# A change to a kernel

A Trainium2 kernel in raw Bass. Each change is traced through the code before it is run; then its result is given, and at the end why.

## The inputs

The reference program's inputs, by name, type and shape:

~~~text
L0_attn_x: float32 [8, 512, 128]
L0_attn_Wq: float32 [128, 128]
L0_attn_bq: float32 [128]
L0_attn_Wdown: float32 [128, 32]
L0_attn_bdown: float32 [32]
L0_attn_Wup: float32 [32, 256]
L0_attn_bup: float32 [256]
L0_attn_Wout: float32 [128, 128]
L0_attn_bout: float32 [128]
L0_ffn_w_gate: int32 [384, 128]
L0_ffn_w_up: int32 [384, 128]
L0_ffn_w_down: int32 [128, 384]
L1_attn_hormone_vectors: float32 [2, 64]
L1_attn_norm_w: float32 [128]
L1_attn_in_proj_w: float32 [128, 512]
L1_attn_conv_w: float32 [256, 4]
L1_attn_conv_b: float32 [256]
L1_attn_x_proj_w: float32 [256, 96]
L1_attn_dt_proj_w: float32 [64, 256]
L1_attn_dt_proj_b: float32 [256]
L1_attn_A_log: float32 [256, 16]
L1_attn_D: float32 [256]
L1_attn_out_proj_w: float32 [256, 128]
L1_ffn_Wg: float32 [128, 8]
L1_ffn_Ws1: float32 [128, 256]
L1_ffn_Ws3: float32 [128, 256]
L1_ffn_Ws2: float32 [256, 128]
L1_ffn_We1: float32 [8, 128, 256]
L1_ffn_We3: float32 [8, 128, 256]
L1_ffn_We2: float32 [8, 256, 128]
~~~

## The kernel

This version passes the check below. Parts that the changes do not touch are left out, as marked.

~~~python
from contextlib import ExitStack
import numpy as np
import concourse.bass as bass
from concourse import mybir
F32 = mybir.dt.float32
BF16 = mybir.dt.bfloat16
I32 = mybir.dt.int32
U32 = mybir.dt.uint32
ALU = mybir.AluOpType
ACT = mybir.ActivationFunctionType
AX = mybir.AxisListType
B, T, D = 8, 512, 128
# ... lines 13 to 15 left out
LAT = 32
FF0 = 384
FT0 = FF0 // 128
DI, N = 256, 16
ST = DI // 128
GROUPS = DI * N // 128
NH = N // 2
DH2 = 128 // NH
CONV = 4
# ... lines 25 to 36 left out
    def __init__(self, sem, per, by=1):
        self.sem, self.per, self.by = sem, per, by
        self.start = 2 * per * by
    def at(self, b, n=None):
        n = self.per if n is None else n
        return (b + 1) * (self.per * self.by) + n * self.by
def constants():
# ... lines 44 to 50 left out
    rope = np.ascontiguousarray(np.stack([cos[q_dim] * scale, sin[q_dim] * scale, cos, sin], 1)).astype(np.float32)
    ident = np.eye(128, dtype=np.float32)
# ... lines 53 to 61 left out
    sum_d = np.zeros((128, 2, 32), np.float32)
    for i in range(2):
        sum_d[part, i, i * H + part // DH] = 1
    sum_g = np.zeros((128, 4, 32), np.float32)
    for i in range(4):
        sum_g[part, i, i * DH + part % DH] = 1
    sum_e = np.zeros((128, 64), np.float32)
    for d in range(DH):
        sum_e[part, part // H * DH + d] = 1
# ... lines 71 to 76 left out
    return {
        "c_rope": rope,
        "c_ident": ident,
        "c_spread": spread.reshape(96, 2, 128),
        "c_gather": gather,
        "c_sum_d": sum_d,
        "c_sum_g": sum_g,
        "c_sum_e": sum_e,
# ... lines 85 to 88 left out
def program(nc, io, out):
    with ExitStack() as ctx:
        def sem(name):
            return ctx.enter_context(nc.semaphore(name))
        def sb(name, shape, dt=F32):
            return ctx.enter_context(nc.sbuf_tensor(name, shape, dt))
        def internal(name, shape):
            return nc.dram_tensor(name, shape, F32, kind="Internal").ap()
        ident = sb("ident", [128, 128])
        norm_w = sb("norm_w", [128, 1])
        win = sb("win", [128, 2 * DI])
        wx = sb("wx", [128, ST, RDT + 2 * N])
        wdt = sb("wdt", [RDT, DI])
        wo1 = sb("wo1", [128, ST, D])
# ... lines 103 to 109 left out
        w_loaded = sem("w_loaded")
        layer1_loads = [(win[:], io["win"]), (wx[:], io["wx"]), (wdt[:], io["wdt"]), (wo1[:], io["wo1"]), (vecs[:], io["vecs"]),
                        (a_log[:], io["a_log"]), (gather[:], io["c_gather"]), (shared_w[:], io["wmoe"][E])]
        moe = dict(
            slots=sb("slots", [128, B * TT, D + 1]), second=sb("second", [128, 2, GT]),
            position=sb("position", [128, 2, 2, GT], U32), tile_expert=sb("tile_expert", [128, 2, NTILE], I32),
            rows=[internal(f"moe_rows{i}", (NPAIR * 512, D + 1)) for i in range(2)],
            sums=[internal(f"moe_sums{i}", (NTILE * 256, D)) for i in range(2)],
            xr=internal("moe_xr", (B, 128, TT, D)), xt=internal("moe_xt", (B, 128, T)), ht=internal("moe_ht", (B, 128, T)))
# ... lines 119 to 121 left out
        first = dict(
            spread=sb("spread", [96, 2, 128], BF16), a_neg=sb("a_neg", [128, GROUPS]), wtap=sb("wtap", [128, CONV, DI]),
            ht=sb("y_ht", [128, 2, CONV - 1 + T]), ur=sb("ur", [128, ST, T]), u0=sb("u0", [128, ST, T]))
        begin = dict(begun=sem("begun"), negated=sem("negated"), tapped=sem("tapped"))
        w = dict(win=win, wx=wx, wdt=wdt, wo1=wo1, conv_b=conv_b, dt_b=dt_b, d_skip=d_skip, a_log=a_log, gather=gather, shared=shared_w)
        banks = {n: ctx.enter_context(nc.psum_tensor(n, shape, F32)) for n, shape in
                 (("p_s_du", [128, 2, T]), ("p_k_misc", [128, T]), ("p_acc_o", [128, T]), ("p_a_gu", [128, 2, T]),
                  ("p_eb_y_acc", [128, 2, T]))}
        with ExitStack() as left, ExitStack() as right:
            zero = layer0(nc, ctx, left, right, io, moe, ident, norm_w[:, 0:1], w_loaded, layer1_loads, hold, first, w, banks, begin)
        with ExitStack() as left, ExitStack() as right:
            one = layer1(nc, ctx, left, right, io, moe, out, ident, w_loaded, len(layer1_loads), hold, first, w, banks, begin,
# ... lines 134 to 165 left out
def layer0(nc, outer, left, right, io, moe, ident, norm_w, w_loaded, layer1_loads, hold, first, w, banks, begin):
    def sb(name, shape, dt=F32):
        return left.enter_context(nc.sbuf_tensor(name, shape, dt))
    def early(name, shape, dt=F32):
        return right.enter_context(nc.sbuf_tensor(name, shape, dt, side="right"))
    def count(name, per, by=1):
        return Count(outer.enter_context(nc.semaphore(name)), per, by)
    NX, NT, NV, NP = 4, 3, 3, 8
    position, tile_expert, rows, second = moe["position"], moe["tile_expert"], moe["slots"], moe["second"]
    wq = early("wq", [128, 2, 128])
    wdown = early("wdown", [128, LAT])
    wup = early("wup", [LAT + 1, 3, 128])
    stats = sb("stats", [128, TT, 6])
    x1 = sb("x1", [128, 2, TT, D])
# ... lines 180 to 186 left out
    xnr = sb("xnr", [128, TT, D])
    xr = sb("xr0", [128, TT, D])
# ... lines 189 to 209 left out
    wout = sb("wout", [128, D])
    bq = sb("bq", [128, 2])
    bdown = sb("bdown", [LAT, 1])
    bout = sb("bout", [128, D])
    rope = early("rope", [128, 4, T])
    sum_d = early("sum_d", [128, 2, 32])
    sum_g = sb("sum_g", [128, 4, 32])
    sum_e = sb("sum_e", [128, 64])
# ... lines 218 to 220 left out
    wd = sb("wd", [128, FT0, D])
# ... lines 222 to 224 left out
    xn = early("xn", [128, TT, D])
# ... lines 226 to 238 left out
    value_prod = sb("value_prod", [128, NP, T])
    rden = sb("rden", [128, T])
    attn = sb("attn", [128, T])
    hid = sb("hid", [128, FT0, T])
    x = sb("x", [128, NX, TT, D])
    zeros = sb("zeros", [128, 4 * (D + 1)])
    prefer = route_c[:, 0:E]
    ramp = route_c[:, E:E + GT]
    up_to = route_c[:, E + GT:E + GT + E * E].rearrange("p (a b) -> p a b", a=E)
    tile_ramp = route_c[:, E + GT + E * E:]
    wg_i = qb[:, 0, 0, 0:FF0].bitcast(I32)
    wu_i = qb[:, 0, 1, 0:FF0].bitcast(I32)
    wd_i = qb[:, 0, 2, 0:FT0 * D].bitcast(I32)
    over_d_f = qb[0:96, 0, 3, 0:256]
    not_below_f = qb[:, 0, 3, 256:384]
    spread_f = qb[0:96, 1, 0, 0:256]
# ... lines 255 to 265 stand in the diff
    n_small = len(small_loads) + 1
    MADE = 5
    made = outer.enter_context(nc.semaphore("made"))
    x_in = [count(f"x_in{i}", 1, 16) for i in range(NX)]
    ln_stats = count("ln_stats", 2)
    ln_var = count("ln_var", 1)
    ln_rstd = count("ln_rstd", 1)
    ln_shift = count("ln_shift", 1)
    ln_done = count("ln_done", 1)
    xt_full = count("xt_full", 1)
    xt_copied = count("xt_copied", 1)
    lat_full = count("lat_full", 1)
    lat_copied = count("lat_copied", 1)
    q_full = count("q_full", 4)
    v_full = count("v_full", 1)
    v_copied = count("v_copied", 1)
    turned = count("turned", 6)
    rq_out = count("rq_out", 1, 16)
    qb_in = [count(f"qb_in{i}", 1, 16) for i in range(4)]
    products = count("products", 4)
# ... lines 286 to 298 left out
    rden_done = count("rden_done", 1)
# ... lines 300 to 320 left out
    ht2_out = count("ht2_out", 1, 16)
    eg_done = count("eg_done", 1)
    route = count("route0", 32)
    ranked = count("ranked", 1)
    sent = [outer.enter_context(nc.semaphore(f"sent{i}")) for i in range(2)]
    second_set = count("second_set", 1)
    zeroed = outer.enter_context(nc.semaphore("zeroed"))
    x_d = io["x"].rearrange("b (t p) d -> b p t d", p=128)
    rq_d = nc.dram_tensor("rq_rows", (4, DH, 4, T), F32, kind="Internal").ap()
    def start(eng, mine):
        for c in mine:
            eng.sem_inc(c.sem, c.start)
    def head(n):
        e, c = divmod(n, 4)
        h = 4 * c + e
        return e, c, h // 8, h % 8 // 2, h % 2
    def sync(sp):
# ... lines 338 to 347 stand in the diff
            sp.wait_ge(turned.sem, turned.at(b, 3))
            hold(sp)
            for into in qb_in:
                sp.wait_ge(into.sem, into.at(b - 1))
                hold(sp)
            sp.dma_start(rq_d.rearrange("i d c t -> (i d c) t"), rq[:]).then_inc(rq_out.sem, 16)
            sp.wait_ge(rq_out.sem, rq_out.at(b))
            hold(sp)
            if b == 1:
                sp.wait_ge(setup, SETUP)
                hold(sp)
            for i in range(4):
                sp.wait_ge(products.sem, products.at(b - 1, i + 1))
                hold(sp)
                rows = rq_d[i].rearrange("d c t -> d (c t)").unsqueeze(0).to_broadcast([H, DH, 4 * T])
                sp.dma_start(qb[:, i].rearrange("p c t -> p (c t)"), rows).then_inc(qb_in[i].sem, 16)
        def stack_parts(b):
# ... lines 365 to 368 left out
                hold(sp)
                for c in range(4):
                    sp.dma_start(stack[32 * i:32 * i + 32, :, c], ex_part[32 * c:32 * c + 32, i]).then_inc(stacked.sem, 16)
        def load(b):
            sp.dma_start(x[:, -b % NX], x_d[b - 1]).then_inc(x_in[(b - 1) % NX].sem, 16)
        def store_pre(b):
            for ready, out_sem, to, tile in ((xr_done, xr_out, moe["xr"], xr), (xt2_copied, xt2_out, moe["xt"], xt2),
                                            (ht2_copied, ht2_out, moe["ht"], ht2)):
                sp.wait_ge(ready.sem, ready.at(b))
                hold(sp)
                sp.dma_start(to[b - 1], tile[:]).then_inc(out_sem.sem, 16)
        def clear(i):
            sp.wait_ge(made, MADE)
            hold(sp)
            for grp in range(2):
                to = moe["rows"][grp][CLEAR * i:CLEAR * i + CLEAR].rearrange("(p a r) c -> p a (r c)", p=128, r=4)
                sp.dma_start(to, zeros[:].unsqueeze(1).to_broadcast([128, CLEAR // 512, 4 * (D + 1)])).then_inc(zeroed, 16)
# ... lines 386 to 394 stand in the diff
                if b == B - 1:
                    for n in (1, 2):
                        sp.wait_ge(ht2_out.sem, ht2_out.at(n))
                        hold(sp)
# ... lines 399 to 404 stand in the diff
                    load(b + 3)
                if b == B:
                    sp.wait_ge(scored.sem, scored.at(B))
                    hold(sp)
                    sp.wait_ge(xt2_out.sem, xt2_out.at(2))
                    hold(sp)
                    layer1["load_xt"](1)
                    layer1["load_xt"](2)
                    layer1["store_bc"](1)
                    layer1["repeat_bc"](1, 0)
                if b == B + 1:
                    for s in range(ST):
                        layer1["store_dt"](1, s)
                    layer1["load_steps"](1, 0)
                    for i in range(3):
                        layer1["stack"](1, 0, i)
                    layer1["load_steps"](1, 1)
# ... lines 422 to 431 left out
    def gpsimd(pool):
        start(pool, [ln_rstd, rest1, part3, pre_root, xr_done, second_set, biased])
        def begin_sets():
# ... lines 435 to 440 left out
            nc.gpsimd.memset(ht[:, :, 0:CONV - 1], 0.0).then_inc(made, 1)
# ... lines 442 to 453 left out
        def add_bias(b):
            if b == 1:
                pool.wait_ge(loaded0, 16 * n_small)
            pool.wait_ge(ln_done.sem, ln_done.at(b))
            nc.gpsimd.tensor_tensor(x[:, -b % NX], x[:, -b % NX], bout[:].unsqueeze(1).to_broadcast([128, TT, D]), ALU.add)\
# ... lines 459 to 462 left out
        def residual(b):
            pool.wait_ge(pre_done.sem, pre_done.at(b, 1))
            pool.wait_ge(xr_out.sem, xr_out.at(b - 1))
            nc.gpsimd.tensor_tensor(xr[:], x1[:, b % 2], rows[:, TT * (b - 1):TT * b, 0:D], ALU.add).then_inc(xr_done.sem, 1)
        def send(kk, tiles):
# ... lines 468 to 472 left out
            if kk == 1 and tiles[0] == 0:
                pool.wait_ge(sent[0], 16 * GT)
                nc.gpsimd.tensor_copy(rows[:, 0:GT, D], second[:, 0]).then_inc(second_set.sem, 1)
# ... lines 476 to 514 left out
    def scalar(act):
        start(act, [ln_done, pre_done, xt_copied, lat_copied, v_copied, sc_copied, exp_done, part1, part2, gated, xt2_copied, ht2_copied, eg_done])
        def normalize(b):
            act.wait_ge(ln_shift.sem, ln_shift.at(b))
            act.wait_ge(xt_full.sem, xt_full.at(b - 1))
            for t in range(TT):
                ins = nc.scalar.activation(xn[:, t], x[:, -b % NX, t], ACT.Identity, bias=below[:, t:t + 1], scale=rstd[:, t:t + 1])
            ins.then_inc(ln_done.sem, 1)
        def pre_normalize(b):
            act.wait_ge(pre_shift.sem, pre_shift.at(b, 2))
            for t in range(TT):
                ins = nc.scalar.activation(rows[:, TT * (b - 1) + t, 0:D], x1[:, b % 2, t], ACT.Identity, bias=below2[:, 0, t:t + 1],
# ... lines 527 to 536 left out
        def copy_latent(b):
            act.wait_ge(lat_full.sem, lat_full.at(b))
            nc.scalar.activation(lat[0:LAT], p_a0[0:LAT], ACT.Identity, bias=bdown[:, 0:1]).then_inc(lat_copied.sem, 1)
# ... lines 540 to 559 left out
            nc.scalar.activation(ex_part[:, 1], ex_rest[:], ACT.Copy).then_inc(part2.sem, 1)
        def gate(b, f):
            act.wait_ge(gate_full.sem, gate_full.at(b, f + 1))
            if f == 0:
                act.wait_ge(acc_full.sem, acc_full.at(b - 1))
            nc.scalar.activation(hid[:, f], p_s[:, 0] if f < 2 else p_a1[:], ACT.Silu, scale=1.0 / 127.0).then_inc(gated.sem, 1)
        def copy_xt2(b):
            act.wait_ge(pre_full.sem, pre_full.at(b, 1))
            act.wait_ge(xt2_out.sem, xt2_out.at(b - 1))
            nc.scalar.activation(xt2[:], p_acc[:], ACT.Copy).then_inc(xt2_copied.sem, 1)
        def copy_ht2(b):
            act.wait_ge(pre_full.sem, pre_full.at(b, 2))
            act.wait_ge(ht2_out.sem, ht2_out.at(b - 1))
            nc.scalar.activation(ht2[:], p_acc[:], ACT.Copy, scale=norm_w).then_inc(ht2_copied.sem, 1)
        def exp_gates(b):
            act.wait_ge(pre_full.sem, pre_full.at(b, 3))
            i = TT * (b - 1)
# ... lines 577 to 589 stand in the diff
                new, old, pre, last, after = b <= B, 1 < b, b > 2, b == B, b == B + 1
                if last:
                    layer1["convolved"](1, 0)
                    layer1["convolved"](1, 1)
                    layer1["silu_u"](1, 0)
                if old:
                    gate(b - 1, 0)
                    gate(b - 1, 1)
                if after:
                    layer1["convolved"](2, 0)
                if pre:
                    pre_normalize(b - 2)
                    copy_xt2(b - 2)
                if new:
                    copy_scores(b, 0)
                if pre:
                    copy_ht2(b - 2)
                    exp_gates(b - 2)
                if new:
                    copy_scores(b, 1)
                if last:
                    layer1["gated"](1, 0)
                    layer1["gated"](1, 1)
                if after:
                    layer1["first_part"](1, 0)
                    layer1["first_part"](1, 1)
                    layer1["second_part"](1, 0)
                    layer1["second_part"](1, 1)
                    layer1["convolved"](2, 1)
                if b < B:
                    copy_v(b + 1)
                if new:
                    exponentials(b)
# ... lines 623 to 629 stand in the diff
                    gate(b - 1, 2)
                if after:
                    layer1["gated"](2, 0)
                if last:
                    layer1["dt_in"](1, 0)
                if new:
                    second_part(b)
                if after:
                    layer1["gated"](2, 1)
                if last:
                    layer1["dt_in"](1, 1)
                    layer1["silu_z"](1, 0)
                    layer1["exp_z"](1)
                    layer1["one_more"](1)
                    layer1["log_in"](1)
                if b + 2 <= B:
                    normalize(b + 2)
                    copy_xt(b + 2)
                    copy_latent(b + 2)
        def tail(k):
            if k == 2:
                pre_normalize(B)
            if k == 4:
                copy_xt2(B)
            if k == 5:
                copy_ht2(B)
            if k == 6:
                exp_gates(B)
        return main, tail
    def vector(dve):
        start(dve, [ln_stats, ln_var, ln_shift, turned, products, maxed, lessened, rden_done, weighed, attn_done, hidden_done, x1_done, pre_stats, pre_shift,
                    route])
        def statistics(b):
            i = (b - 1) % NX
            dve.wait_ge(x_in[i].sem, x_in[i].at((b - 1) // NX + 1))
            for t in range(TT):
# ... lines 666 to 674 left out
        def shift_mean(b):
            dve.wait_ge(ln_rstd.sem, ln_rstd.at(b))
            dve.wait_ge(ln_done.sem, ln_done.at(b - 1))
            nc.vector.scalar_tensor_tensor(below[:], mv[:, :, 0], -1.0, rstd[:], ALU.mult, ALU.mult).then_inc(ln_shift.sem, 1)
        def rope_q(b):
            dve.wait_ge(q_full.sem, q_full.at(b, 1))
            dve.wait_ge(turned.sem, turned.at(b - 1))
            nc.vector.scalar_tensor_tensor(turn[:], p_a0[:], bq[:, 0:1], rope[:, 0], ALU.add, ALU.mult).then_inc(turned.sem, 1)
            dve.wait_ge(q_full.sem, q_full.at(b, 2))
            nc.vector.scalar_tensor_tensor(p_a1[:], p_a1[:], bq[:, 1:2], rope[:, 1], ALU.add, ALU.mult).then_inc(turned.sem, 1)
            dve.wait_ge(turned.sem, turned.at(b, 2))
            dve.wait_ge(rq_out.sem, rq_out.at(b - 1))
            nc.vector.tensor_tensor(rq[:], turn[:], p_a1[:], ALU.add).then_inc(turned.sem, 1)
        def rope_k(b):
            dve.wait_ge(q_full.sem, q_full.at(b, 3))
            dve.wait_ge(turned.sem, turned.at(b, 3))
            nc.vector.tensor_tensor(turn[:], p_a0[:], rope[:, 2], ALU.mult).then_inc(turned.sem, 1)
            dve.wait_ge(q_full.sem, q_full.at(b, 4))
            nc.vector.tensor_tensor(p_a1[:], p_a1[:], rope[:, 3], ALU.mult).then_inc(turned.sem, 1)
            dve.wait_ge(turned.sem, turned.at(b, 5))
            dve.wait_ge(products.sem, products.at(b - 1))
            nc.vector.tensor_tensor(p_k[:], turn[:], p_a1[:], ALU.add).then_inc(turned.sem, 1)
        def score_products(b, i):
            if i == 0:
                dve.wait_ge(turned.sem, turned.at(b))
            dve.wait_ge(qb_in[i].sem, qb_in[i].at(b))
            dve.wait_ge(scored.sem, scored.at(b, i - 1) if i >= 2 else scored.at(b - 1, i + 3))
            nc.vector.tensor_tensor(score_prod[:, i % 2], qb[:, i], p_k[:].unsqueeze(1).to_broadcast([128, 4, T]), ALU.mult)\
# ... lines 703 to 709 left out
        def less_maximum(b, j):
            dve.wait_ge(maxed.sem, maxed.at(b, j + 1))
            nc.vector.tensor_tensor(sc[:, j].rearrange("p (t h g) -> p t h g", t=TT, g=H), scores_of(j),
                                    negmax[:, j].unsqueeze(3).to_broadcast([128, TT, H // 2, H]), ALU.add)\
# ... lines 714 to 773 left out
        def choose(grp):
            done = lambda n: route.at(grp + 1, n)
            wide = lambda a: a.unsqueeze(2).to_broadcast([128, GT, E])
# ... lines 777 to 785 left out
            for i in range(2):
# ... lines 787 to 790 left out
                nc.vector.tensor_tensor(eq[:], eq[:], prefer.unsqueeze(1).to_broadcast([128, GT, E]), ALU.mult).then_inc(route.sem, 1)
# ... lines 792 to 810 left out
            nc.vector.tensor_tensor(rows[:, GT * grp:GT * grp + GT, D], best[:, 0], total[:, 0], ALU.mult).then_inc(route.sem, 1)
            nc.vector.tensor_tensor(second[:, grp], best[:, 1], total[:, 0], ALU.mult).then_inc(route.sem, 1)
        def place(grp):
# ... lines 814 to 819 left out
            nc.vector.tensor_tensor(over[:], number.unsqueeze(2).to_broadcast([128, E, GT]),
                                    ramp.unsqueeze(1).to_broadcast([128, E, GT]), ALU.is_gt).then_inc(route.sem, 1)
# ... lines 822 to 824 left out
            nc.vector.tensor_tensor(until[:], tiles_of[:, 0].unsqueeze(1).to_broadcast([128, E, E]), up_to, ALU.mult).then_inc(route.sem, 1)
# ... lines 826 to 828 left out
            nc.vector.tensor_tensor(tiles_of[:, 1], tile_end[:], tiles_of[:, 0], ALU.subtract).then_inc(route.sem, 1)
            after(25)
            nc.vector.scalar_tensor_tensor(slot[:], tiles_of[:, 1].unsqueeze(1).to_broadcast([128, GT, E]), 256.0, rank,
                                           ALU.mult, ALU.add).then_inc(route.sem, 1)
            after(26)
            for i in range(2):
                nc.vector.tensor_tensor(eq[:], one_hot[:, i], slot[:], ALU.mult).then_inc(route.sem, 1)
                after(27 + 2 * i)
                with nc.allow_low_precision("row numbers are exact"):
                    nc.vector.tensor_reduce(position[:, grp, i], eq[:], AX.X, ALU.add).then_inc(route.sem, 1)
                after(28 + 2 * i)
            nc.vector.tensor_tensor(passed[:], tile_end[:].unsqueeze(1).to_broadcast([128, NTILE, E]),
                                    tile_ramp.unsqueeze(2).to_broadcast([128, NTILE, E]), ALU.is_le).then_inc(route.sem, 1)
            after(31)
            with nc.allow_low_precision("counts up to 8 are exact"):
                nc.vector.tensor_reduce(tile_expert[:, grp], passed[:], AX.X, ALU.add).then_inc(route.sem, 1)
        def main(layer1):
# ... lines 846 to 851 stand in the diff
            nc.vector.tensor_copy(wd[:].rearrange("p f d -> p (f d)"), wd_i).then_inc(setup, 1)
# ... lines 853 to 861 stand in the diff
                    score_products(b, 0)
                if old:
                    hidden(b - 1, 0)
                if pre:
                    pre_statistics(b - 2)
                if new:
                    score_products(b, 1)
                if old:
                    hidden(b - 1, 1)
                if pre:
                    pre_means(b - 2)
                if after:
                    layer1["second_rest"](1, 0)
                if b == 5:
                    dve.wait_ge(w_loaded, 16 * (len(layer1_loads) + 1))
                    dve.wait_ge(begin["begun"], 1)
                    nc.vector.tensor_scalar(a_neg[:], a_neg[:], -1.0, None, ALU.mult).then_inc(begin["negated"], 1)
                    nc.vector.tensor_tensor(wtap[:], wtap[:], w["win"][:, 0:DI].unsqueeze(1).to_broadcast([128, CONV, DI]), ALU.mult)\
                        .then_inc(begin["tapped"], 1)
                if b < B:
                    rope_q(b + 1)
# ... lines 883 to 889 left out
                if old:
# ... lines 891 to 902 left out
                if old:
                    for n in range(4, H):
                        value_products(b - 1, n)
                        if n == 9 and b + 2 <= B:
                            shift_mean(b + 2)
# ... lines 908 to 911 left out
                elif b + 2 <= B:
                    shift_mean(b + 2)
                if new:
                    denominators(b)
                if old:
# ... lines 917 to 932 left out
    def tensor(pe):
        start(pe, [xt_full, lat_full, q_full, v_full, scored, sc_turned, shifted, den_full, eb_full, valued,
                   gate_full, up_full, acc_full, pre_full, ranked])
        def turn_x(b):
            pe.wait_ge(ln_done.sem, ln_done.at(b))
            if b > 2:
                pe.wait_ge(hidden_done.sem, hidden_done.at(b - 3))
                pe.wait_ge(lessened.sem, lessened.at(b - 2))
            elif b == 2:
                pe.wait_ge(v_copied.sem, v_copied.at(1))
            for t in range(TT):
                ins = nc.tensor.transpose(p_a0[:, bass.ts(t, 128)], xn[:, t], ident[:])
            ins.then_inc(xt_full.sem, 1)
        def latent(b):
            pe.wait_ge(xt_copied.sem, xt_copied.at(b))
            nc.tensor.matmul(p_a0[0:LAT], wdown[:], xt[:, b % NT], start=True, stop=True).then_inc(lat_full.sem, 1)
        def project_q(b):
            pe.wait_ge(lat_copied.sem, lat_copied.at(b))
            nc.tensor.matmul(p_a0[:], wq[:, 0], xt[:, b % NT], start=True, stop=True).then_inc(q_full.sem, 1)
            pe.wait_ge(rden_done.sem, rden_done.at(b - 2))
            nc.tensor.matmul(p_a1[:], wq[:, 1], xt[:, b % NT], start=True, stop=True).then_inc(q_full.sem, 1)
        def project_k(b):
            pe.wait_ge(turned.sem, turned.at(b, 1))
            nc.tensor.matmul(p_a0[:], wup[:, 0], lat[:], start=True, stop=True).then_inc(q_full.sem, 1)
            pe.wait_ge(turned.sem, turned.at(b, 3))
            nc.tensor.matmul(p_a1[:], wup[:, 1], lat[:], start=True, stop=True).then_inc(q_full.sem, 1)
        def project_v(b):
            pe.wait_ge(turned.sem, turned.at(b, 4))
            nc.tensor.matmul(p_a0[:], wup[:, 2], lat[:], start=True, stop=True).then_inc(v_full.sem, 1)
        def sum_scores(b, i):
            pe.wait_ge(products.sem, products.at(b, i + 1))
            if i == 0:
                pe.wait_ge(exp_done.sem, exp_done.at(b - 1))
                pe.wait_ge(gated.sem, gated.at(b - 1, 2))
            if i == 2:
                pe.wait_ge(hidden_done.sem, hidden_done.at(b - 1, 2))
            j, e = divmod(i, 2)
            if b == B and e == 0:
                pe.wait_ge(begin["u_taken"].sem, begin["u_taken"].at(1, j + 1))
            for c in range(4):
                ins = nc.tensor.matmul(p_s[32 * c:32 * c + 32, j], sum_d[:, e], score_prod[:, e, c], start=(e == 0), stop=(e == 1))
            ins.then_inc(scored.sem, 1)
        def turn_scores(b, j):
            pe.wait_ge(sc_copied.sem, sc_copied.at(b, j + 1))
            if j == 0:
                pe.wait_ge(turned.sem, turned.at(min(b + 1, B)))
# ... lines 979 to 982 left out
            for t in range(TT):
                ins = nc.tensor.transpose((p_a0 if j else p_a1)[:, bass.ts(t, 128)], sc[:, j, bass.ts(t, 128)], ident[:])
            ins.then_inc(sc_turned.sem, 1)
        def shift(b, j):
            pe.wait_ge(lessened.sem, lessened.at(b, j + 1))
            for t in range(TT):
                ins = nc.tensor.transpose(p_s[:, j, bass.ts(t, 128)], sc[:, j, bass.ts(t, 128)], ident[:])
            ins.then_inc(shifted.sem, 1)
        def sum_exp(b):
# ... lines 992 to 994 left out
            for j in range(2):
                ins = nc.tensor.matmul(p_a1[64 * j:64 * j + 64], sum_e[:], ex[:, j], start=True, stop=True)
# ... lines 997 to 1005 left out
        def sum_values(b, e):
# ... lines 1007 to 1013 left out
            for c in range(4):
                ins = nc.tensor.matmul(p_acc[32 * c:32 * c + 32], sum_g[:, e], value_prod[:, (4 * e + c) % NP],
                                       start=(e == 0), stop=(e == 3))
            ins.then_inc(valued.sem, 1)
        def ffn_gate(b, f):
            if f == 0:
                pe.wait_ge(exp_done.sem, exp_done.at(b))
                if b == 1:
                    pe.wait_ge(setup, SETUP)
                if b == B - 1:
                    pe.wait_ge(begin["u_taken"].sem, begin["u_taken"].at(1, 2))
            elif f == 1:
                pe.wait_ge(gated.sem, gated.at(b, 1))
            elif b < B:
                pe.wait_ge(lessened.sem, lessened.at(b + 1, 1))
            else:
                pe.wait_ge(rden_done.sem, rden_done.at(b))
            nc.tensor.matmul(p_s[:, 0] if f < 2 else p_a1[:], wg[:, bass.ts(f, 128)], xt[:, b % NT], start=True, stop=True).then_inc(gate_full.sem, 1)
        def ffn_up(b, f):
            if f == 1:
                pe.wait_ge(hidden_done.sem, hidden_done.at(b, 1))
            if f == 2 and b < B:
                pe.wait_ge(lessened.sem, lessened.at(b + 1))
            nc.tensor.matmul(p_s[:, 1] if f < 2 else p_a0[:], wu[:, bass.ts(f, 128)], xt[:, b % NT], start=True, stop=True).then_inc(up_full.sem, 1)
        def project_out(b):
            pe.wait_ge(attn_done.sem, attn_done.at(b))
            pe.wait_ge(hidden_done.sem, hidden_done.at(b))
            for t in range(TT):
                nc.tensor.matmul(p_acc[:, bass.ts(t, D)], attn[:, bass.ts(t, 128)], wout[:], start=(t == 0), stop=False)
                for f in range(FT0):
                    ins = nc.tensor.matmul(p_acc[:, bass.ts(t, D)], hid[:, f, bass.ts(t, 128)], wd[:, f],
                                           start=False, stop=(t == TT - 1 and f == FT0 - 1))
            ins.then_inc(acc_full.sem, 1)
        def pre_turn(b, i):
# ... lines 1048 to 1050 left out
            else:
                pe.wait_ge(x1_done.sem, x1_done.at(b))
                pe.wait_ge(eg_done.sem, eg_done.at(b - 1))
            for t in range(TT):
                ins = nc.tensor.transpose(p_acc[:, bass.ts(t, 128)], xnr[:, t] if i else rows[:, TT * (b - 1) + t, 0:D], ident[:])
            ins.then_inc(pre_full.sem, 1)
        def gate_logits(b):
            pe.wait_ge(ht2_copied.sem, ht2_copied.at(b))
            for t in range(TT):
                ins = nc.tensor.matmul(p_acc[:, bass.ts(t, E)], xt2[:, bass.ts(t, 128)], wgate[:], start=True, stop=True)
            ins.then_inc(pre_full.sem, 1)
        def ranks(grp):
            pe.wait_ge(route.sem, route.at(grp + 1, 15))
            pe.wait_ge(eg_done.sem, eg_done.at(B - 2 if grp == 0 else B))
            for t in range(GT):
                nc.tensor.matmul(p_acc[:, t * E:GT * E], ones[:], mask[:, t].unsqueeze(1).to_broadcast([128, GT - t, E]),
                                 start=(t == 0), stop=False)
# ... lines 1068 to 1074 stand in the diff
            project_q(1)
            project_k(1)
# ... lines 1077 to 1082 stand in the diff
                    layer1["project_u"](2, 0, (0, 1))
                if old:
                    ffn_gate(b - 1, 0)
                    ffn_up(b - 1, 0)
                if b < B:
                    project_q(b + 1)
                if old:
                    ffn_gate(b - 1, 1)
                if new:
                    sum_scores(b, 0)
                if old:
                    ffn_up(b - 1, 1)
                    spread_exp(b - 1, 0)
                    spread_exp(b - 1, 1)
                if after:
                    layer1["project_u"](2, 0, (2, 3))
                if new:
                    sum_scores(b, 1)
                if pre:
                    pre_turn(b - 2, 0)
                if b < B:
                    project_k(b + 1)
# ... lines 1105 to 1118 left out
                if old:
# ... lines 1120 to 1128 left out
                if old:
# ... lines 1130 to 1134 left out
                if old:
# ... lines 1136 to 1143 left out
                if old:
                    ffn_gate(b - 1, 2)
                    spread_exp(b - 1, 8)
                    spread_exp(b - 1, 9)
                    sum_values(b - 1, 1)
                    ffn_up(b - 1, 2)
                    spread_exp(b - 1, 10)
                    if last:
                        layer1["dt_proj"](1, 0)
                    if after:
                        layer1["project_z"](2, 0)
                    spread_exp(b - 1, 11)
                    spread_exp(b - 1, 12)
                    spread_exp(b - 1, 13)
                    sum_values(b - 1, 2)
                    if last:
                        layer1["dt_proj"](1, 1)
                    if after:
                        layer1["project_z"](2, 1)
                    spread_exp(b - 1, 14)
                    spread_exp(b - 1, 15)
                if new:
                    sum_exp(b)
                if old:
                    sum_values(b - 1, 3)
                if b + 2 <= B:
                    turn_x(b + 2)
                if old:
                    project_out(b - 1)
                if b + 2 <= B:
                    latent(b + 2)
                if b == B - 1:
                    pe.wait_ge(w_loaded, 16 * (len(layer1_loads) + 1))
                    pe.wait_ge(begin["tapped"], 1)
                    pe.wait_ge(exp_done.sem, exp_done.at(b))
                    layer1["project_u"](1, 0, range(CONV))
                    layer1["project_u"](1, 1, range(CONV))
        def tail(k):
            if k == 3:
                pre_turn(B, 0)
            if k == 4:
                pre_turn(B, 1)
# ... lines 1186 to 1192 left out
def layer1(nc, outer, left, right, io, moe, out, ident, w_loaded, n_loads, hold, first, w, banks, begin, before):
    def sb(name, shape, dt=F32):
        return left.enter_context(nc.sbuf_tensor(name, shape, dt))
    def early(name, shape, dt=F32):
        return right.enter_context(nc.sbuf_tensor(name, shape, dt, side="right"))
    def count(name, per, by=1):
        return Count(outer.enter_context(nc.semaphore(name)), per, by)
# ... lines 1200 to 1221 left out
    spread, a_neg, ht, wtap, ur = (first[n] for n in ("spread", "a_neg", "ht", "wtap", "ur"))
    sz, b_rep, c_rep = ([early(f"{n}0", [128, *shape]), None] for n, shape in (("sz", [ST, T]), ("b_rep", [2, T]), ("c_rep", [2, T])))
    xr = sb("y_xr", [128, B, TT, D])
# ... lines 1225 to 1227 left out
    xg = sb("xg", [128, NX, 4, D + 1])
# ... lines 1229 to 1231 left out
    os = sb("os", [128, NO, 4, D])
# ... lines 1233 to 1237 left out
    xr_in = [outer.enter_context(nc.semaphore(f"xr_in{i}")) for i in range(2)]
# ... lines 1239 to 1282 left out
    sent = [outer.enter_context(nc.semaphore(f"y_sent{i}")) for i in range(2)]
    second_set = outer.enter_context(nc.semaphore("y_second_set"))
    brought = [outer.enter_context(nc.semaphore(f"brought{b}")) for b in range(1, B + 1)]
    stored = outer.enter_context(nc.semaphore("y_stored"))
# ... lines 1287 to 1315 left out
    def turned(pair):
# ... lines 1317 to 1334 left out
    def sync(sp):
        start(sp, [*xt_in, *ht_in, bc_out, bc_in, *stacked, *dt_out, *steps_in, *wm_in, *xg_in, *os_out])
        def load_ht(b):
            sp.wait_ge(prep_full.sem, prep_full.at(b - 2, Z1))
            hold(sp)
            sp.dma_start(ht[:, b % 2, CONV - 1:], moe["ht"][b - 1]).then_inc(ht_in[b % 2].sem, 16)
# ... lines 1341 to 1357 left out
        def load_weights(j, t):
# ... lines 1359 to 1367 left out
            sp.dma_start(wm[:, r], io["wmoe"][bass.ds(expert, 1)].rearrange("o p c -> p (o c)")).then_inc(wm_in[r].sem, 16)
# ... lines 1369 to 1399 left out
        def load_steps(b, m):
# ... lines 1401 to 1412 left out
            rows = dt_d[b % 2, s, DH2 * i:DH2 * i + DH2].unsqueeze(1).to_broadcast([DH2, NH, 4 * T])
# ... lines 1414 to 1420 left out
        def repeat_bc(b, p):
# ... lines 1422 to 1427 left out
            for i, tile in enumerate((b_rep, c_rep)):
                rows = bc_d[N * i:N * i + N].rearrange("(n h) t -> n (h t)", h=2).unsqueeze(0).to_broadcast([DH2, NH, 2 * T])
# ... lines 1430 to 1451 left out
        def batch(b, p, old, new, nxt, tail):
# ... lines 1453 to 1503 left out
    def gpsimd(pool):
# ... lines 1505 to 1522 left out
        def times_c(b, p, i):
# ... lines 1524 to 1527 left out
            c = c_rep[p][:, order[2 * i][3]].unsqueeze(1).to_broadcast([128, 2, T])
# ... lines 1529 to 1535 left out
        def send(kk, t):
# ... lines 1537 to 1539 left out
            if kk == 1 and t == 0:
                pool.wait_ge(sent[0], 16 * GT)
                nc.gpsimd.tensor_copy(slots[:, GT:2 * GT, D], second[:, 1]).then_inc(second_set, 1)
# ... lines 1543 to 1561 left out
        def batch(b, p, old, new, nxt, tail):
            q = 1 - p
            for k in range(GROUPS):
# ... lines 1565 to 1569 left out
                if old and k == 0 and b <= B:
# ... lines 1571 to 1573 left out
                if old and k == 5 and b <= B:
# ... lines 1575 to 1591 left out
    def scalar(act):
# ... lines 1593 to 1659 left out
        def copy_xg(j):
# ... lines 1661 to 1664 left out
            nc.scalar.activation(xgt[:, j % 2, 0:n], turned(j)[:, 0:256 * n].rearrange("p (t r) -> p t r", t=n), ACT.Copy).then_inc(xg_copied.sem, 1)
        def gate(v, j):
            nc.scalar.activation(warm[:], w["conv_b"][:, 0:1], ACT.Silu)
            act.wait_ge(g_full.sem, g_full.at(v))
            act.wait_ge(down_done.sem, down_done.at(v - 1))
            n = size(j)
            nc.scalar.activation(sg[:, 0:n], p_gu[:, 0:n], ACT.Silu).then_inc(g_read.sem, 1)
        def weigh(v, j):
            act.wait_ge(down_done.sem, down_done.at(v))
            act.wait_ge(os_out[j % NO].sem, os_out[j % NO].at(j // NO))
            for i in range(2 * size(j)):
                ins = nc.scalar.activation(os[:, j % NO, i], p_o[:, bass.ts(i, 128)], ACT.Copy, scale=xg[:, j % NX, i, D:D + 1])
            ins.then_inc(os_done.sem, 1)
        def batch(b, p, old, new, nxt, tail):
            q = 1 - p
            for k in range(GROUPS):
# ... lines 1681 to 1692 left out
                for _, j, v in due(b, k, 1):
                    gate(v, j)
# ... lines 1695 to 1724 left out
    def vector(dve):
# ... lines 1726 to 1754 left out
        def times_c(p, i):
            dve.wait_ge(scanned.sem, scanned.at(B, 2 * i + 2))
            n = (GROUPS * (B - 1) + 2 * i) % NA
            c = c_rep[p][:, order[2 * i][3]].unsqueeze(1).to_broadcast([128, 2, T])
# ... lines 1759 to 1782 left out
        def batch(b, p, old, new, nxt, tail):
            q = 1 - p
            for k in range(GROUPS):
# ... lines 1786 to 1794 left out
                if old and k == 4:
# ... lines 1796 to 1798 left out
                if old and k == (11 if b == B else 9):
# ... lines 1800 to 1811 left out
    def tensor(pe):
# ... lines 1813 to 1815 left out
        def project_u(b, n, taps):
            if taps[0] == 0:
# ... lines 1818 to 1822 left out
            for k in taps:
                ins = nc.tensor.matmul(bank(b, U0 + n)[:, :], wtap[:, k, bass.ts(n, 128)], ht[:, b % 2, k:k + T], start=(k == 0), stop=(k == CONV - 1))
            if taps[-1] == CONV - 1:
                ins.then_inc(prep_full.sem, 1)
        def project_z(b, n):
# ... lines 1828 to 1831 left out
            nc.tensor.matmul(p_misc[:], w["win"][:, bass.ts(ST + n, 128)], ht[:, b % 2, CONV - 1:], start=True, stop=True)\
# ... lines 1833 to 1861 left out
        def turn_pair(j):
# ... lines 1863 to 1870 left out
            for i in range(2 * size(j)):
                ins = nc.tensor.transpose(turned(j)[:, bass.ts(i, 128)], xg[:, j % NX, i, 0:D], ident[:])
            ins.then_inc(xg_turned.sem, 1)
        def gate(v, b, j, t):
            if j is None:
                if t == 0:
                    pe.wait_ge(xt_in[b % 2].sem, xt_in[b % 2].at((b + 1) // 2))
                    pe.wait_ge(half_done.sem, half_done.at(v - 1))
                ins = nc.tensor.matmul(p_gu[:, t], shared[:, bass.ts(t, 128)], xt[:, b % 2], start=True, stop=True)
            elif t < size(j):
                pe.wait_ge(wm_in[(2 * j + t) % NR].sem, wm_in[(2 * j + t) % NR].at(use(j, t)))
                if t == 0:
                    pe.wait_ge(xg_copied.sem, xg_copied.at(j + 1))
                    pe.wait_ge(half_done.sem, half_done.at(v - 1))
                for f in range(FT1):
                    ins = nc.tensor.matmul(p_gu[:, t, bass.ts(f, 256)], wm[:, (2 * j + t) % NR, bass.ts(f, 128)], xgt[:, j % 2, t], start=True, stop=True)
            if t == size(j) - 1:
                ins.then_inc(g_full.sem, 1)
# ... lines 1889 to 1899 left out
        def down(v, b, j, t):
            if t == 0:
                pe.wait_ge(half_done.sem, half_done.at(v))
            if j is None:
                if t == 0:
                    pe.wait_ge(res_done.sem, res_done.at(b - 1))
                for i in range(TT):
                    ins = nc.tensor.matmul(p_acc[:, bass.ts(i, D)], sg[:, t, bass.ts(i, 128)],
# ... lines 1908 to 1918 left out
        def out_proj(b, s):
            pe.wait_ge(y_done.sem, y_done.at(b, s + 1))
            for t in range(TT):
                ins = nc.tensor.matmul(p_acc[:, bass.ts(t, D)], yt[:, s, bass.ts(t, 128)], w["wo1"][:, s], start=False, stop=(s == ST - 1 and t == TT - 1))
            ins.then_inc(acc_full.sem, 1)
        def batch(b, p, old, new, nxt, tail):
            q = 1 - p
            for k in range(GROUPS):
# ... lines 1927 to 1940 left out
                for t in range(2):
                    for c, j, v in due(b, k, t):
                        gate(v, c, j, t)
# ... lines 1944 to 1946 left out
                if old and k == 3:
                    gather_y(b - 1, GROUPS // 4 - 1)
                if old and k == (10 if b == B else 7):
# ... lines 1950 to 1967 left out
def laid_out(i):
# ... lines 1969 to 1977 left out
    wup = np.concatenate([a["L0_attn_Wup"], a["L0_attn_bup"][None]], 0)
# ... lines 1979 to 1984 left out
    by_half = lambda v: v.reshape(E + 1, FT1, 128, D).transpose(0, 2, 1, 3).reshape(E + 1, 128, FT1 * D)
    return {
        "x": c(a["L0_attn_x"]),
        "wq": c(np.stack([a["L0_attn_Wq"][:, q] for q in q_cols], 1)),
        "wdown": c(a["L0_attn_Wdown"]),
        "wup": c(np.stack([wup[:, k] for k in up_cols], 1)),
        "wout": c(a["L0_attn_Wout"]),
        "bq": c(np.stack([a["L0_attn_bq"][q] for q in q_cols], 1)),
        "bdown": c(a["L0_attn_bdown"][:, None]),
        "bout": c(a["L0_attn_bout"][None]),
        "wg": c(a["L0_ffn_w_gate"].T),
        "wu": c(a["L0_ffn_w_up"].T),
        "wd": c(a["L0_ffn_w_down"].T.reshape(FT0, 128, D).transpose(1, 0, 2)),
# ... lines 1998 to 2000 left out
        "taps": c(a["L1_attn_conv_w"].T),
# ... lines 2002 to 2004 left out
        "wo1": c(a["L1_attn_out_proj_w"].reshape(ST, 128, D).transpose(1, 0, 2)),
# ... lines 2006 to 2009 left out
def kernel(**inputs):
# ... lines 2011 to 2014 left out
    io = {n: nc.dram_tensor("in_" + n, v.shape, mybir.dt.from_np(v.dtype), kind="ExternalInput").ap() for n, v in arrays.items()}
    out = nc.dram_tensor("out", (B, T, D), F32, kind="ExternalOutput").ap()
    program(nc, io, out)
    return run_bass_kernel_spmd(nc, [{"in_" + n: v for n, v in arrays.items()}], core_ids=[0]).results[0]["out"]
~~~

## The check

Each version is built for the chip and then run in the instruction-level simulator with its race detector on. The run must end, and the outputs must be finite and agree with the reference within bounds. A version can fail by a data race, a semaphore race, a deadlock, NaN or inf, wrong values, a read of memory that it has not written, or a refusal by the build. The simulator fills memory that was never written with NaN and refuses most reads of bytes that still belong to an earlier tile. The race detector takes semaphore waits and drains, with what follows from them, as order. Queue order serves between TensorE's matmuls and transposes, except in the row-tile case below; on another engine it does not order a compute instruction's write after an earlier compute instruction's read, whatever the distance. It also counts as data races, when nothing orders them, two engines on one PSUM bank and 32-partition quadrant, reads included; two matmuls from different row tiles of one tiling mode into one bank and quadrant; and two Pool instructions in which different Q7 cores both read or both write the same 16 partitions, the cores being counted from each operand's start partition. A wait on an engine's compute instruction covers its earlier compute instructions. Most reads of SBUF or PSUM bytes last written under another tensor's name are refused, padding included.

## Change 1, to the kernel above

~~~diff
--- before.py
+++ after.py
@@ -255,11 +255,12 @@
     p_s, p_k, p_acc, p_a, p_eb = (banks[n] for n in ("p_s_du", "p_k_misc", "p_acc_o", "p_a_gu", "p_eb_y_acc"))
     p_a0, p_a1 = p_a[:, 0], p_a[:, 1]
     spread, a_neg, wtap, ht = (first[n] for n in ("spread", "a_neg", "wtap", "ht"))
+    loaded_first = outer.enter_context(nc.semaphore("loaded_first"))
     loaded0 = outer.enter_context(nc.semaphore("loaded0"))
     setup = outer.enter_context(nc.semaphore("setup"))
-    small_loads = [(ident[:], "c_ident"), (wq[:], "wq"), (wdown[:], "wdown"), (wup[:], "wup"), (wout[:], "wout"),
-                   (bq[:], "bq"), (bdown[:], "bdown"), (rope[:], "c_rope"),
-                   (sum_d[:], "c_sum_d"), (sum_g[:], "c_sum_g"), (sum_e[:], "c_sum_e"),
+    first_loads = [(ident[:], "c_ident"), (wdown[:], "wdown"), (bdown[:], "bdown"), (wq[:], "wq"), (bq[:], "bq"), (rope[:], "c_rope"),
+                   (wup[:], "wup")]
+    small_loads = [(sum_d[:], "c_sum_d"), (sum_e[:], "c_sum_e"), (sum_g[:], "c_sum_g"), (wout[:], "wout"),
                    (wg_i, "wg"), (wu_i, "wu"), (wd_i, "wd"), (over_d_f, "c_over_d"), (spread_f, "c_spread"),
                    (not_below_f, "c_not_below"), (route_c[:], "c_route"), (wgate[:], "wgate"), (norm_w, "norm_w")]
     SETUP = 6
@@ -338,10 +339,8 @@
         start(sp, [*x_in, rq_out, *qb_in, stacked, xr_out, xt2_out, ht2_out])
         def begin_loads():
             sp.dma_start(x[:, -1 % NX], x_d[0]).then_inc(x_in[0].sem, 16)
-            for tile, name in small_loads:
-                source = io[name].rearrange("r i c -> r (i c)") if name == "c_spread" else io[name]
-                sp.dma_start(tile, source).then_inc(loaded0, 16)
-            sp.dma_start(bout[:], io["bout"].to_broadcast([128, D])).then_inc(loaded0, 16)
+            for tile, name in first_loads:
+                sp.dma_start(tile, io[name]).then_inc(loaded_first, 16)
             for b in (2, 3, 4):
                 sp.dma_start(x[:, -b % NX], x_d[b - 1]).then_inc(x_in[b - 1].sem, 16)
         def repeat_q(b):
@@ -386,9 +385,6 @@
         def main(layer1):
             begin_loads()
             repeat_q(1)
-            for tile, source in layer1_loads:
-                sp.dma_start(tile, source).then_inc(w_loaded, 16)
-            sp.dma_start(wtap[:], io["taps"].unsqueeze(0).to_broadcast([128, CONV, DI])).then_inc(w_loaded, 16)
             for b in range(1, B + 2):
                 if b < B:
                     repeat_q(b + 1)
@@ -399,6 +395,10 @@
                         layer1["load_ht"](n)
                 if b <= B:
                     stack_parts(b)
+                if b == 2:
+                    for tile, source in layer1_loads:
+                        sp.dma_start(tile, source).then_inc(w_loaded, 16)
+                    sp.dma_start(wtap[:], io["taps"].unsqueeze(0).to_broadcast([128, CONV, DI])).then_inc(w_loaded, 16)
                 if b > 1 and b + 3 <= B:
                     sp.wait_ge(x1_done.sem, x1_done.at(b - 1))
                     hold(sp)
@@ -577,13 +577,18 @@
             nc.scalar.activation(eg[:, i:i + TT], p_acc[:, 0:TT * E].rearrange("p (t e) -> p t e", e=E), ACT.Exp, scale=-1.0)\
                 .then_inc(eg_done.sem, 1)
         def main(layer1):
+            for tile, name in small_loads:
+                source = io[name].rearrange("r i c -> r (i c)") if name == "c_spread" else io[name]
+                nc.scalar.dma_start(tile, source).then_inc(loaded0, 16)
+            nc.scalar.dma_start(bout[:], io["bout"].to_broadcast([128, D])).then_inc(loaded0, 16)
             normalize(1)
-            act.wait_ge(loaded0, 16 * n_small)
+            act.wait_ge(loaded_first, 16 * len(first_loads))
             act.wait_ge(made, MADE)
             copy_xt(1)
             copy_latent(1)
+            normalize(2)
             copy_v(1)
-            normalize(2)
+            act.wait_ge(loaded0, 16 * n_small)
             copy_xt(2)
             copy_latent(2)
             for b in range(1, B + 2):
@@ -623,7 +628,7 @@
                     first_part(b)
                 if last:
                     layer1["copy_xd"](1)
-                if b == 3:
+                if b == 4:
                     act.wait_ge(w_loaded, 16 * (len(layer1_loads) + 1))
                     nc.scalar.activation(a_neg[:], w["a_log"][:], ACT.Exp).then_inc(begin["begun"], 1)
                 if old:
@@ -846,6 +851,9 @@
             statistics(1)
             shift_mean(1)
             statistics(2)
+            shift_mean(2)
+            dve.wait_ge(loaded_first, 16 * len(first_loads))
+            rope_q(1)
             dve.wait_ge(loaded0, 16 * n_small)
             nc.vector.tensor_copy(wg[:], wg_i).then_inc(setup, 1)
             nc.vector.tensor_copy(wu[:], wu_i).then_inc(setup, 1)
@@ -853,9 +861,7 @@
             nc.vector.tensor_copy(over_d[:].rearrange("p i c -> p (i c)"), over_d_f).then_inc(setup, 1)
             nc.vector.tensor_copy(not_below[:], not_below_f).then_inc(setup, 1)
             nc.vector.tensor_copy(spread[:].rearrange("r i c -> r (i c)"), spread_f).then_inc(setup, 1)
-            rope_q(1)
             rope_k(1)
-            shift_mean(2)
             for b in range(1, B + 2):
                 new, old, pre, after = b <= B, 1 < b, b > 2, b == B + 1
                 if new:
@@ -1068,7 +1074,7 @@
             nc.tensor.matmul(p_acc[:, 0:GT * E], not_below[:], mask[:].rearrange("p t e -> p (t e)"), start=False, stop=True)
             nc.tensor.matmul(p_acc[:, GT * E:GT * E + E], ones[:], mask_sum[:], start=True, stop=True).then_inc(ranked.sem, 1)
         def main(layer1):
-            pe.wait_ge(loaded0, 16 * n_small)
+            pe.wait_ge(loaded_first, 16 * len(first_loads))
             pe.wait_ge(made, MADE)
             turn_x(1)
             latent(1)
@@ -1077,6 +1083,7 @@
             project_v(1)
             turn_x(2)
             latent(2)
+            pe.wait_ge(loaded0, 16 * n_small)
             for b in range(1, B + 2):
                 new, old, pre, last, after = b <= B, 1 < b, b > 2, b == B, b == B + 1
                 if after:
~~~

### Trace

1. The hunks, in order.
- 255: new semaphore `loaded_first`; the load list splits into `first_loads` (ident, wdown, bdown, wq, bq, rope, wup: 7) and `small_loads` (13 entries). `n_small = len(small_loads) + 1` becomes 14.
- 338: `begin_loads` on SP issues `first_loads` onto `loaded_first`; small loads and `bout` leave SP.
- 386 and 399: `layer1_loads` and `wtap` (semaphore `w_loaded`) move to SP trip `b == 2`, after `stack_parts(2)`.
- 577: ScalarE issues `small_loads` and `bout` onto `loaded0`, waits `loaded_first`, moves `normalize(2)` before `copy_v(1)`, waits `loaded0` after it.
- 623: the `w_loaded` wait and the `a_neg` exponential move from `b == 3` to `b == 4`.
- 846 and 853: VectorE runs `shift_mean(2)` and `rope_q(1)` before the `loaded0` wait and the six `setup` copies.
- 1068 and 1077: TensorE waits `loaded_first` first, `loaded0` after `latent(2)`.

2. Counts. `loaded_first` gets 7 × 16 = 112, and all three waits ask `16 * len(first_loads)` = 112. `loaded0` gets 13 × 16 + 16 = 224 = `16 * n_small`. Both waits are at the full total, which the Trainium skill's page "DMA: Bandwidth & Descriptors" gives as the only value meaning all data landed. For `Count`, `at(b, n) = (b+1)·per·by + n·by`; `at(0)` equals `start`, and `at(1)` needs batch 1 complete.

3. Are the DMAs legal from ScalarE? The same page lists ACT as a hardware-descriptor queue like SP, without cast or accumulate. The operands are those SP used: `wg_i`, `wu_i`, `wd_i` remain I32 views, so no cast appears by the move. One extra semaphore is added; the total cannot be formed from the printed lines.

4. Does moving `shift_mean(2)` up deadlock? It waits `ln_rstd.at(2)` and `ln_done.at(1)`. `normalize(1)` on ScalarE follows only the DMA issues, and waits `ln_shift.at(1)` (from `shift_mean(1)`, earlier) and `xt_full.at(0)` (start value). So `ln_done.at(1)` arrives. `ln_rstd` is started and so incremented by Pool; Pool's main is left out. A cycle would need Pool to wait, before its second `ln_rstd` increment, on something VectorE produces after `shift_mean(2)`. The printed `add_bias(1)` waits only `loaded0` and `ln_done.at(1)`, neither of which depends on VectorE past `shift_mean(1)`. `residual` belongs to later trips. No printed line forms the cycle.

5. `below` and `rstd` overwrite. `shift_mean(2)` writes `below` after `ln_done.at(1)`, which covers the reads in `normalize(1)`. The waits travel with the function, so the write-after-read stays ordered.

6. Does `normalize(2)` before `copy_v(1)` deadlock? It waits `ln_shift.at(2)` and `xt_full.at(1)`. `shift_mean(2)` now precedes `rope_q(1)`, and needs nothing from ScalarE beyond `normalize(1)`. `xt_full.at(1)` comes from `turn_x(1)`. ScalarE has already done `copy_xt(1)` and `copy_latent(1)`, so `project_q(1)` gets `lat_copied.at(1)`. Then `rope_q(1)`, `project_k(1)`, `rope_k(1)`, `project_v(1)`, `copy_v(1)` follow. The write of `xn` is ordered after the transposes reading it by `xt_full.at(1)`. `turn_x(2)` still waits `ln_done.at(2)` and `v_copied.at(1)` before writing `p_a0`; PSUM order is as before.

7. Who reads a small-load tile before `loaded0`?
- TensorE: `turn_x` reads ident, `latent` wdown, `project_q` wq, `project_k`/`project_v` wup. All are first loads. `sum_d`, `sum_e`, `sum_g`, `wout`, `wgate` are read inside the loop, behind the new `pe.wait_ge(loaded0, ...)`.
- ScalarE: `copy_latent` reads `bdown`, a first load. The bodies of `copy_xt` and `copy_v` are left out. `norm_w` is printed only in `copy_ht2`, after the wait.
- VectorE: `rope_q(1)` reads `bq` and `rope`, behind the new 112 wait. The staging views in `qb` are copied behind `loaded0`.
- Pool: `add_bias(1)` has its own `loaded0` wait for `bout`.

8. The staging area in `qb`. Suspicion: the small loads now write `qb` from ScalarE's queue, and SP's broadcast in `repeat_q` overwrites `qb`. What orders the two? Before, `rope_q(1)` came after the six `setup` copies on VectorE, so `turned.at(1, 3)` covered them. `repeat_q(1)` now passes `turned.at(1, 3)` before the copies may have run. But it then executes `if b == 1: sp.wait_ge(setup, SETUP)` before the four `dma_start(qb[:, i]...)`. `SETUP = 6` equals the six copies (wg, wu, wd, over_d, not_below, spread), each incrementing by 1. Those copies follow `dve.wait_ge(loaded0, 224)`. The chain is: staging DMA, `loaded0`, copies, `setup`, broadcast. Both the write-after-write and the write-after-read are ordered. The copies wait on nothing from SP's later work, so no cycle forms.

9. `rq` store. `rope_q(1)` writes `rq` after `rq_out.at(0)`; SP stores it after `turned.at(1, 3)` = 12 + 3 = 15. The increments on `turned` keep their order: three from `rope_q(1)`, three from `rope_k(1)`. `rope_k(1)` keeps its waits `q_full.at(1, 3)` and `turned.at(1, 3)`.

10. The delayed `w_loaded` loads. SP trip 2 runs `repeat_q(3)`, `stack_parts(2)`, then the loads. `repeat_q(3)` waits `turned.at(3, 3)` (from `rope_q(3)`, VectorE trip 2) and `products.at(2, ·)` (trip 2). `stack_parts(2)` has its waits left out; it sources `ex_part` of batch 2, produced in part by `first_part`/`second_part` in ScalarE trip 2. The waiters on `w_loaded` sit at ScalarE trip 4, VectorE trip 5 and TensorE trip 7, all later than what SP needs, so no cycle. The total is still 9 × 16 = 144, all issued in one place.

11. Is any layer-1 weight read before `w_loaded`? `a_log` is read behind the wait at trip 4. `win` and `wtap` at VectorE trip 5 behind its own wait, and `begun` (trip 4 of ScalarE) precedes that trip's need. `project_u(1, ...)` waits `w_loaded` and `tapped`. Remaining layer-1 calls occur at `b == B` or later on engines that passed the wait; layer 1's Pool code is left out. The destination tiles are allocated in `program` under their own names and alias nothing printed.

12. The nine issues now stand directly before the `x` reload in trip 2; its wait `x1_done.at(b - 1)` is unchanged. `clear` waits `made` itself.

13. Weighing. Every moved read has a matching full-count wait, and the traced prologue has no cycle among the printed lines. The riskiest new exposure is SP's broadcast into `qb` once `rope_q(1)` no longer follows the staging copies; `sp.wait_ge(setup, SETUP)` closes it. The unseen Pool order and the bodies of `copy_xt` and `copy_v` leave some doubt, but no printed line shows a fault. The forecast is a pass.

Verdict before the run: it passes the check (chance of passing: 80 in 100).

### Result

The version failed with a data race.

~~~text
PsumBankConflict: PSUM bank conflict (core 0): PE WRITE(p_a_gu) and the earlier DVE READ(p_a_gu) both use PSUM bank 5, partitions 0-31, and nothing orders them: the earlier instruction is DVE instruction #32 and engine PE is only synchronized with DVE instructions through #30.
Prior Instruction I-4924 : DVE TensorTensor wait:S[products]>=8 out=[dt.float32@p_k_misc_set:[[512, 128], [1, 512]]] in=[dt.float32@turn_set:[[512, 128], [1, 512]], dt.float32@p_a_gu_set+512:[[1024, 128], [1, 512]]] op=AluOpType.add  update:S[turned]++1
Current Instruction I-7794 :  PE Matmult wait:S[rden_done]>=2 out=[dt.float32@p_a_gu_set+512:[[1024, 128], [1, 512]]] in=[dt.float32@xt_set+1024:[[1536, 128], [1, 512]], dt.float32@wq_set+128:[[256, 128], [1, 128]]] start_tensor_calc=True stop_tensor_calc=True tile_size=(128, 128) tile_position=(0, 0)  update:S[q_full]++1
~~~

## Trying a fix

The PE write is the second matmul of `project_q(2)`: `xt_set+1024` is slot 2 of `xt`, and its wait `rden_done>=2` is only the start count. DVE #32 is the last add of `rope_k(1)`, which reads `p_a1` and raises `turned` to 18. PE's last wait on DVE, `turned.at(1, 4)` in `project_v(1)`, reaches #30. Before, `shift_mean(2)` stood behind `rope_k(1)`, so `ln_shift`, `normalize(2)`, `ln_done` and `turn_x(2)` carried that order to PE. The added line `shift_mean(2)` ahead of `rope_q(1)` cut this chain. `v_copied.at(1)` protects `p_a0`, not `p_a1`. A repair can make the `p_a1` write wait for all six increments of the previous batch. Waiting in `project_q` keeps the early shift; later batches already have `rope_k(b - 1)` likely before `shift_mean(b)`.

~~~diff
--- before.py
+++ after.py
@@ -957,4 +957,5 @@
             nc.tensor.matmul(p_a0[:], wq[:, 0], xt[:, b % NT], start=True, stop=True).then_inc(q_full.sem, 1)
             pe.wait_ge(rden_done.sem, rden_done.at(b - 2))
+            pe.wait_ge(turned.sem, turned.at(b - 1))
             nc.tensor.matmul(p_a1[:], wq[:, 1], xt[:, b % NT], start=True, stop=True).then_inc(q_full.sem, 1)
         def project_k(b):
~~~

For batch 2 the wait asks for 18, the increment of DVE #32, so the bank 5 read ends first. For batch 1 it asks for 12, the start count. `rope_k(b - 1)` needs only earlier matmuls, so no cycle forms. `rope_q(b)` may raise `turned` beside this wait, but only after waiting for the same count itself, so that is no semaphore race. The remaining risk is another order that the old place of `shift_mean(2)` gave in left-out lines. Chance of passing: 84 in 100.

The patched version passed the check.

The run confirms that the one wait clears the reported conflict and that no second fault that the check can see lay behind it; it was not run on a chip. The patch cures the fault and keeps the early `shift_mean(2)` and the split loads. "`rope_k(b - 1)` needs only earlier matmuls" is false: it also waits `products.at(b - 2)`, VectorE's own count, which still closes no cycle. That later batches were already ordered is a guess at left-out lines.

## Why change 1 failed

The rule comes from the Trainium skill's page "PSUM — Partial Sum Buffer": two engines on one bank and quadrant must be kept apart by a semaphore, since an overlap raises a collision error and readers mostly get wrong data. Before the change, the place of `shift_mean(2)` behind `rope_k(1)` supplied that order. The gap exists on a chip too, but TensorE first makes several round trips through ScalarE, so an actual overlap is a matter of timing.

The trace in hindsight. Step 6 went wrong with "PSUM order is as before". It checked `p_a0` through `turn_x(2)`, but no step traced `p_a1`, and no step visited `project_q(2)`, TensorE's first matmuls in trip `b = 1`.

Steps 4 and 5 tested the move of `shift_mean(2)` only for deadlock and for `below`. They did not ask what its `ln_shift` increment covered through its place on VectorE. Step 8 asked this question for `rope_q(1)` and the staging copies, but not for this move.

The printed code showed the gap. Step 2 had `at(0)` equal to `start`, so `rden_done.at(b - 2)` is empty at `b = 2`, and `project_v` waits only `turned.at(b, 4)` of six. Step 13's "Every moved read has a matching full-count wait" covered loads only, and its "no printed line shows a fault" is false. Its "riskiest new exposure", the broadcast into `qb`, was not the fault.

Step 11 is also wrong in "Remaining layer-1 calls occur at `b == B` or later on engines that passed the wait": SP calls `layer1["load_ht"](n)` at `b == B - 1`, and no printed line of SP waits `w_loaded`. It did no harm, since `load_ht` moves `moe["ht"]` and reads no layer-1 weight. The patched version leaves that call as it was and passes.

To carry over. When an instruction that increments a semaphore moves earlier on its engine, list the instructions it jumps over and recheck each later access, from another engine or from its own, that conflicts with them, such as a write to a buffer they read or write, a read of a buffer they write, from another engine any access, reads included, to a PSUM bank and quadrant they touch, and, from its own engine, the row-tile and Pool pairs that the check names. Do it for every trip, the first ones included, where a wait such as `at(b - 2)` is already met by the start value.
